# A change to a kernel

A Trainium2 kernel in raw Bass. Each change is traced through the code before it is run; then its result is given, and at the end why.

## The inputs

From the reference program:

~~~python
kernel_name = 'mk_vit_tower_d2_tok_img256_r4_d0c51f'
~~~

The reference program's inputs, by name, type and shape:

~~~text
x: float32 [64, 64, 64, 3]
L0_tok_fc0_w: float32 [3, 64]
L0_tok_fc0_b: float32 [64]
L0_tok_w1r: float32 [4, 64, 64, 16, 16]
L0_tok_w1i: float32 [4, 64, 64, 16, 16]
L0_tok_w2r: float32 [4, 64, 64, 16, 16]
L0_tok_w2i: float32 [4, 64, 64, 16, 16]
L0_tok_pw_w: float32 [4, 64, 64]
L0_tok_pw_b: float32 [4, 64]
L0_tok_gamma: float32 [4, 64]
L0_tok_beta: float32 [4, 64]
L0_tok_fc1_w: float32 [64, 128]
L0_tok_fc1_b: float32 [128]
L0_tok_fc2_w: float32 [128, 1]
L0_tok_fc2_b: float32 [1]
L0_attn_t: float32 [4]
L0_attn_w_qkv: float32 [64, 384]
L0_attn_mem_kv: float32 [2, 4, 32, 4]
L0_attn_w_out: float32 [128, 64]
L0_attn_b_out: float32 [64]
L0_attn_g_out: float32 [64]
L0_attn_g_pre: float32 [64]
L0_ffn_Wg: float32 [8, 64]
L0_ffn_bg: float32 [8]
L0_ffn_W1: float32 [8, 256, 64]
L0_ffn_b1: float32 [8, 256]
L0_ffn_W2: float32 [8, 64, 256]
L0_ffn_b2: float32 [8, 64]
L1_attn_Wq: float32 [64, 64]
L1_attn_bq: float32 [64]
L1_attn_Wk: float32 [64, 64]
L1_attn_bk: float32 [64]
L1_attn_Wv: float32 [64, 64]
L1_attn_bv: float32 [64]
L1_attn_Wo: float32 [64, 64]
L1_attn_bo: float32 [64]
L1_ffn_gate_w: float32 [64, 16]
L1_ffn_gate_b: float32 [16]
L1_ffn_w1: float32 [16, 64, 128]
L1_ffn_b1: float32 [16, 128]
L1_ffn_w2: float32 [16, 128, 64]
L1_ffn_b2: float32 [16, 64]
L1_ffn_gamma: float32 [64]
L1_ffn_beta: float32 [64]
~~~

## The kernel

This version passes the check below. Parts that the changes do not touch are left out, as marked.

~~~python
from contextlib import ExitStack
import numpy as np
import concourse.bass as bass
from concourse import mybir
F32 = mybir.dt.float32
F16 = mybir.dt.float16
ACT = mybir.ActivationFunctionType
ALU = mybir.AluOpType
AX = mybir.AxisListType
P = 128
C = 64
S = 64
PX = S * S
M1, M2 = 16, 16
K1 = 2 * M1
L = 4
CH = 4
NCH = K1 // CH
MC = CH * M2
Q = 4
GI = 2 * Q
BK = 512
EPS = 1e-5
ENGINES = 5
def dft_constants():
    h = np.arange(S)
    k1 = np.concatenate([np.arange(M1), np.arange(S - M1, S)])
    k2 = np.arange(M2)
    w_ang = 2 * np.pi * np.outer(h, k2) / S
    h_ang = 2 * np.pi * np.outer(h, k1) / S
    ga = np.block([[np.cos(h_ang).T, np.sin(h_ang).T], [-np.sin(h_ang).T, np.cos(h_ang).T]]) / S
    ga = ga.reshape(2, 2, M1, 2 * S).transpose(1, 0, 2, 3).reshape(2 * K1, 2 * S)
    fb = np.stack([2 * np.cos(w_ang).T, -2 * np.sin(w_ang).T], 0)
    fb[0, 0], fb[1, 0] = 1.0, 0.0
    fb2 = np.kron(np.eye(2), fb.reshape(2 * M2, S) / S)
    g0 = np.stack([np.kron(np.eye(2), np.cos(h_ang)), np.kron(np.eye(2), -np.sin(h_ang))], 1)
    cs, sn = np.cos(w_ang), np.sin(w_ang)
    part = np.stack([np.stack([cs, -sn], 1), np.stack([sn, cs], 1)], 0)
    f0 = np.einsum("pwrk,ij->pwirjk", part, np.eye(3)).reshape(2, 2, 96, 6 * M2).transpose(2, 0, 1, 3)
    quad = lambda t: np.tile(t, (4, 1))
    fw_q = quad(np.concatenate([np.cos(w_ang), -np.sin(w_ang)], 1).reshape(2, 32, 2 * M2).transpose(1, 0, 2).reshape(32, 4 * M2))
    hc, hs = np.cos(h_ang).reshape(2, 32, K1), np.sin(h_ang).reshape(2, 32, K1)
    gh_q = np.stack([np.stack([hc, -hs], 2), np.stack([hs, hc], 2)], 2)
    gh_q = quad(gh_q.transpose(1, 0, 2, 3, 4).reshape(32, 8 * K1))
    dc = np.zeros((1, K1))
    dc[0, 0] = PX
    consts = {"c_fw_q": fw_q, "c_gh_q": gh_q, "c_ga": np.tile(ga, (2, 1)), "c_fb2": fb2, "c_g0": g0.reshape(P, 4 * K1),
# ... lines 48 to 50 left out
def tower_layout(x, fc0_w, fc0_b, w1r, w1i, w2r, w2i, pw_w):
    x, fc0_w, fc0_b, pw_w, w1r, w1i, w2r, w2i = (
        np.asarray(t) for t in (x, fc0_w, fc0_b, pw_w, w1r, w1i, w2r, w2i))
    B = x.shape[0]
# ... lines 55 to 61 left out
    out["pw_t"] = np.ascontiguousarray(pw_w.transpose(0, 2, 1))
    f = np.zeros((6 * M2 + 1, M2, 2, C), np.float32)
    for ri in range(2):
        for j in range(3):
            for k in range(M2):
                f[(ri * 3 + j) * M2 + k, k, ri] = fc0_w[j]
    f[6 * M2, 0, 0] = fc0_b
    out["fc0_modes"] = f.reshape(6 * M2 + 1, M2, P)
    out["fc0_t"] = np.ascontiguousarray(fc0_w.T)
    out["fc0_b"] = fc0_b
    return out
def build(nc, d, B, out):
    NP, NG = B // 2, B // GI
    MB = 16
    NB = B // MB
    with ExitStack() as ctx:
        def sem(name):
            return ctx.enter_context(nc.semaphore(name))
        def sb(name, shape):
            return ctx.enter_context(nc.sbuf_tensor(name, shape, F32))
        spec_in = nc.dram_tensor("spec_in", [NCH, P, B, MC], F32, kind="Internal").ap()
        spec_out = nc.dram_tensor("spec_out", [M2, P, B * C // 2], F32, kind="Internal").ap()
        y_dram = nc.dram_tensor("y_dram", [NP, P, PX], F32, kind="Internal").ap()
        ident = sb("ident", [P, P])
        fwq = sb("fwq", [P, 4 * M2])
        ghq = sb("ghq", [P, 8 * K1])
        ga = sb("ga", [P, 2 * S])
        fb2 = sb("fb2", [P, 2 * S])
        half = sb("half", [P, P])
# ... lines 91 to 105 left out
        ARENA = 45800
        arena = sb("arena", [P, ARENA])
        def at(off, *shape, parts=P):
            n = int(np.prod(shape))
            assert off + n <= ARENA, (off, shape)
            v = arena[0:parts, off:off + n]
            if len(shape) == 2:
                v = v.rearrange("p (a b) -> p a b", a=shape[0])
            if len(shape) == 3:
                v = v.rearrange("p (a b c) -> p a b c", a=shape[0], b=shape[1])
            if len(shape) == 4:
                v = v.rearrange("p (a b c e) -> p a b c e", a=shape[0], b=shape[1], c=shape[2])
            return v
        banks = ctx.enter_context(nc.psum_tensor("bank", [P, 8, BK], F32))
        bank = [banks[:, i, :] for i in range(8)]
# ... lines 121 to 124 left out
        def phase_end(eng, n):
            eng.sem_inc(waited[eng.engine], 1)
            eng.drain().then_inc(phase_done, 1)
            eng.wait_ge(phase_done, ENGINES * n)
            eng.sem_inc(waited[eng.engine], 1)
# ... lines 130 to 136 left out
        z0 = [at(384 + 256 * u, 256, parts=96) for u in range(2)]
        v0 = at(1024, B, K1, parts=6 * M2 + 1)
        f0m = at(1024 + B * K1, M2, P, parts=6 * M2 + 1)
        f0c = at(1024 + B * K1 + M2 * P, 4, 96, parts=96)
        g0 = at(1024 + B * K1 + M2 * P + 384, P)
        spec0 = [at(8192 + u * NCH * MB * MC, NCH, MB, 2, K1) for u in range(2)]
        assert 1024 + B * K1 + M2 * P + 512 <= 8192
        def sync_spectrum0(sp):
            loads = [(ident[:], "c_ident"), (fwq[:], "c_fw_q"), (ghq[:], "c_gh_q"), (ga[:], "c_ga"),
                     (half[:], "c_half"), (f0m, "fc0_modes"), (f0c, "c_f0"), (g0, "c_g0")]
            for dst, name in loads:
                sp.dma_start(dst, d[name]).then_inc(const_loaded, 16)
            for u in range(2):
                sp.dma_start(fb2[u * C:(u + 1) * C, :], d["c_fb2"]).then_inc(const_loaded, 16)
            sp.dma_start(v0[6 * M2:6 * M2 + 1, :, :],
                         d["c_dc"].rearrange("a (b k) -> a b k", b=1).to_broadcast([1, B, K1])).then_inc(const_loaded, 16)
            sp.wait_ge(zeroed, 3)
            for u in range(2):
                half_p = slice(u * C, (u + 1) * C)
                sp.dma_start(fc0b[half_p, :], d["fc0_b"].rearrange("(c a) -> c a", a=1)).then_inc(const_loaded, 16)
                sp.dma_start(fc0t[half_p, C * u:C * u + 3], d["fc0_t"]).then_inc(const_loaded, 16)
# ... lines 158 to 167 left out
        N_CONST = 16 * (9 + 2 + 10 + 3)
        def tensor_spectrum0(pe):
# ... lines 170 to 191 left out
            with pe.Fori(0, NB) as t:
                for k in range(M2):
                    pe.wait_ge(fc0_copied, t * M2 + (k + 1))
                    pe.matmul(bank[4 + k % 4][:], f0m[:, k, :],
                              v0[:, bass.ds(t * MB, MB), :].rearrange("p b k -> p (b k)"),
                              start=True, stop=True).then_inc(fc0_done, 1)
        def vector_spectrum0(dve):
# ... lines 199 to 203 left out
            for u in range(2):
                half_p = slice(u * C, (u + 1) * C)
                dve.tensor_copy(wst[half_p, :], bank[0][half_p, u * C:(u + 1) * C]).then_inc(pw0_copied, 1)
            dve.tensor_tensor(pwb[:], bank[1][:, 0:1], pwb[:], ALU.add).then_inc(pw0_copied, 1)
# ... lines 208 to 214 left out
            with dve.Fori(0, NB // 2 if NB > 1 else 1) as t:
                for u in range(2 if NB > 1 else 1):
                    for k in range(M2):
                        dve.wait_ge(fc0_done, t * (2 * M2) + (u * M2 + k + 1))
                        if k == 0:
                            dve.wait_ge(spec0_free, t * 2 + (u + 1))
# ... lines 221 to 223 left out
        def scalar_spectrum0(act):
            act.sem_inc(spec0_free, 2)
            for t in range(NB):
                act.wait_ge(fc0_copied, 4 + M2 * (t + 1))
                act.dma_start(spec_in[:, :, t * MB:(t + 1) * MB, :].rearrange("h p b m -> p h (b m)"),
                              spec0[t % 2].rearrange("p h b m k -> p h (b m k)")).then_inc(spec0_stored, 16)
                act.wait_ge(spec0_stored, 16 * (t + 1))
                act.sem_inc(spec0_free, 1)
        def gpsimd_spectrum0(pool):
            pool.memset(fc0t[:], 0.0).then_inc(zeroed, 1)
            pool.memset(pw[:], 0.0).then_inc(zeroed, 1)
            pool.memset(bn[:], 0.0).then_inc(zeroed, 1)
# ... lines 236 to 241 left out
        HB = C // 2
# ... lines 243 to 245 left out
        USES = [len(range(u, NCH, 3)) for u in range(3)]
        def third(l, c):
            return l * (USES[c % 3] * 16) + (c // 3 * 16 + 16)
        def sync_mix(sp, l, first):
            def load(c):
                u = c % 3
                if c > 2:
                    sp.wait_ge(mix_done, (l * NCH + c) * 2 - 4)
                sp.dma_start(s_sb[u][:, 0], spec_in[c]).then_inc(s_loaded[u], 16)
                sp.dma_start(w_sb[u], d["w_modes"][l, c]).then_inc(w_loaded[u], 16)
            def store(c):
                for v in range(2):
                    sp.wait_ge(mixed_turned, (l * NCH + c) * 8 + (4 * v + 12))
                    sp.dma_start(spec_out[2 * c + v], m_sb[c % 2][v].rearrange("p b o -> p (b o)")).then_inc(mixed_stored[c % 2], 16)
            for c in range(3):
                load(c)
            for u in range(2):
                half_p = slice(u * C, (u + 1) * C)
                for dst, name in ((gamma, "gamma"), (beta, "beta")):
                    sp.dma_start(dst[half_p, :], d[name][l].rearrange("(c a) -> c a", a=1)).then_inc(layer_loaded, 16)
# ... lines 266 to 294 left out
        def scalar_mix(act, l, first):
            if first:
                act.sem_inc(mixed_stored[0], 16 * 2)
                act.sem_inc(mixed_stored[1], 16 * 2)
            for c in range(NCH):
                u = c % 3
                act.wait_ge(s_loaded[u], third(l, c))
                act.activation(s_sb[u][0:C, 1], s_sb[u][C:P, 0], ACT.Copy).then_inc(imag_up, 1)
# ... lines 303 to 305 left out
            def rotate(c):
                u = c % 3
                dve.wait_ge(s_loaded[u], third(l, c))
                dve.sem_inc(waited[dve.engine], 1)
                dve.tensor_copy(s_sb[u][C:P, 1], s_sb[u][0:C, 0]).then_inc(real_down, 1)
                dve.wait_ge(imag_up, l * NCH + (c + 1))
                dve.tensor_scalar(s_sb[u][C:P, 0], s_sb[u][C:P, 0], -1.0, None, ALU.mult).then_inc(imag_negated, 1)
# ... lines 313 to 325 left out
        h_ready = sem("h_ready")
        rows_done, rows_turned = sem("rows_done"), sem("rows_turned")
        y_done, y_copied, y_seen = sem("y_done"), sem("y_copied"), sem("y_seen")
        y_stored = [sem("y_stored_even"), sem("y_stored_odd")]
# ... lines 330 to 334 left out
        O1 = 7 * PX
        grp = [at(O1 + v * HB * GI * M2, M2, GI, HB) for v in range(2)]
        O1 += C * GI * M2
        RP = S // 2
        ROW2 = RP * S
        a2 = [[at(O1 + (2 * u + par) * C * RP, C, RP) for par in range(2)] for u in range(2)]
        O1 += 4 * C * RP
        hpx = lambda v: v.rearrange("p (h x) -> p h x", h=2)
        by_half = lambda v: v.rearrange("p (v h x) -> p v h x", v=2, h=2)
        LEAD = 4
        CHAN = (slice(0, C), slice(C, P))
        FREQ = (slice(C, P), slice(0, C))
        h_zeroed, filled = sem("h_zeroed"), [sem(f"filled{u}") for u in range(2)]
        def sync_inverse(sp, l, first):
            if first:
                sp.sem_inc(grp_free, 1)
                for u in range(2):
                    sp.sem_inc(y_stored[u], 16)
                for v in range(2):
                    sp.sem_inc(in_loaded[v], NP * 16)
            def load_group(g, i):
                if g > 1 and i == 0:
                    sp.wait_ge(grp_free, l * NG + g)
                k2 = slice(i * M2 // Q, (i + 1) * M2 // Q)
                sp.dma_start(grp[g % 2][:, k2].rearrange("p m b o -> p m (b o)"),
                             spec_out[k2, :, g * (GI * HB):(g + 1) * (GI * HB)].rearrange("m p x -> p m x")).then_inc(grp_loaded[g % 2], 16)
            def load_half(p, v):
                if p > 0:
                    sp.wait_ge(h_ready, (l * NP + p) * 4 + (2 * v - 2))
                sp.dma_start(yin[v].rearrange("p h x -> p (h x)"), y_dram[p][:, v * ROW2:(v + 1) * ROW2]).then_inc(in_loaded[v], 16)
            def load_x(p):
                if p > 1:
                    sp.wait_ge(y_done, p * 4 + 4)
                for par in range(2):
                    sp.dma_start(hin[p % 2][par][C * par:C * par + 3, :],
                                 d["x_pair"][p, 3 * par:3 * par + 3, :]).then_inc(x_loaded[p % 2], 16)
            for i in range(Q):
                load_group(0, i)
            if first:
                sp.wait_ge(h_zeroed, 4)
            for p in range(NP):
                if first:
                    load_x(p)
                else:
                    for v in range(2):
                        load_half(p, v)
                if p // Q + 1 < NG:
                    load_group(p // Q + 1, p % Q)
        def fill_basis(eng, u):
            for par in range(2):
                eng.tensor_copy(hin[u][par][FREQ[par]].rearrange("p (h r x) -> p h r x", h=2, r=RP),
                                hpx(fb2[FREQ[par], :]).unsqueeze(2).to_broadcast([C, 2, RP, S])).then_inc(filled[u], 1)
        def gpsimd_inverse(pool, l, first):
            for par in range(2):
                pool.tensor_copy(a2[1][par][CHAN[par]], wst[CHAN[par], :].unsqueeze(2).to_broadcast([C, C, RP])).then_inc(filled[1], 1)
        def tensor_inverse(pe, l, first):
            if first:
                pe.sem_inc(y_done, 8)
            def rows(p):
                n, q = l * NP + p, p % Q
                if q == 0:
                    pe.wait_ge(grp_loaded[p // Q % 2], l * (NG // 2 * 64) + (p // Q // 2 * 64 + 64))
                pe.wait_ge(rows_turned, n * 8 + 8)
                pe.sem_inc(waited[pe.engine], 1)
                for r in range(2):
                    for v in range(2):
                        for par in range(2):
                            k_p = slice(v * C, (v + 1) * C)
                            mm = pe.matmul(bank[2 * v + r][FREQ[par], :], ga[k_p, r * S:(r + 1) * S],
                                           grp[p // Q % 2][k_p, :, par * Q + q, :], start=True, stop=True,
                                           tile_position=(v * C, (1 - par) * C))
                mm.then_inc(rows_done, 1)
                if q == Q - 1:
                    pe.wait_ge(rows_done, n + 1)
                    pe.sem_inc(grp_free, 1)
            def columns(p, T):
                n, u = l * NP + p, p % 2
                if T == 0 and first:
                    pe.wait_ge(x_loaded[u], p // 2 * 32 + 32)
                if T % 2 == 0 and not first:
                    pe.wait_ge(h_ready, n * 4 + (T + 2))
                if T == 0:
                    pe.wait_ge(rows_turned, n * 8 + 16)
                    if p == 1:
                        pe.wait_ge(filled[1], (l + 1) * 4)
                pe.wait_ge(y_copied, n * 4 + (T + 1))
                pe.sem_inc(waited[pe.engine], 1)
                for j in range(8):
                    rp = 8 * T + j
                    for par in range(2):
                        mm = pe.matmul(hpx(bank[4 + T % 2 * 2 + j // 4][CHAN[par], :])[:, :, j % 4 * S:(j % 4 + 1) * S],
                                       a2[p % 2][par][:, :, rp], hpx(hin[u][par])[:, :, rp * S:(rp + 1) * S], start=True, stop=True)
                mm.then_inc(y_done, 1)
            pe.wait_ge(filled[0], (l + 1) * 4)
            rows(0)
            for p in range(NP):
                if p < NP - 1:
                    rows(p + 1)
                for T in range(4):
                    columns(p, T)
            pe.wait_ge(bn_step, l * BN_STEPS + 2)
            pe.wait_ge(y_copied, (l + 1) * (NP * 4) + 2)
            pe.matmul(bank[0][:, 0:1], half[:], bn[:, 0:1], start=True, stop=True).then_inc(bn_sum, 1)
            pe.wait_ge(bn_step, l * BN_STEPS + 4)
            pe.matmul(bank[1][:, 0:1], half[:], bn[:, 4:5], start=True, stop=True).then_inc(bn_sum, 1)
        BN_STEPS = 8
        def scalar_inverse(act, l, first):
            if first:
                act.sem_inc(y_copied, 2)
                act.sem_inc(h_ready, 4 * NP)
            def gelu(s):
                p, v, par = s // 4, s // 2 % 2, s % 2
                u = p % 2
                if first or p >= NP:
                    return
                if par == 0:
                    act.wait_ge(in_loaded[v], l * (NP * 16) + (p * 16 + 16))
                    act.sem_inc(waited[act.engine], 1)
                px = slice(v * (ROW2 // 2), (v + 1) * (ROW2 // 2))
                act.activation(hpx(hin[u][par][CHAN[par]])[:, :, px], yin[v][CHAN[par]], ACT.Gelu, bias=shift[CHAN[par], :], scale=scale[CHAN[par], :]).then_inc(h_ready, 1)
            def y_out(p, T):
                n, u = l * NP + p, p % 2
                if T == 0:
                    act.wait_ge(y_stored[u], l * (NP // 2 * 16) + (p // 2 * 16 + 16))
                    act.wait_ge(y_seen, n * 8 + 8)
                act.wait_ge(y_done, n * 4 + (T + 9))
                y = by_half(yout[u])[:, T // 2, :, T % 2 * BK:T % 2 * BK + BK].rearrange("p h (b x) -> p b h x", b=2)
                act.activation(y, banks[:, 4 + T % 2 * 2:6 + T % 2 * 2, :].rearrange("p b (h x) -> p b h x", h=2), ACT.Identity,
                               bias=pwb[:]).then_inc(y_copied, 1)
                if T == 3:
                    act.wait_ge(y_copied, n * 4 + 6)
                    act.dma_start(y_dram[p], yout[u]).then_inc(y_stored[u], 16)
            for par in range(2):
                act.activation(a2[0][par][CHAN[par]], wst[CHAN[par], :].unsqueeze(2).to_broadcast([C, C, RP]),
                               ACT.Copy).then_inc(filled[0], 1)
            for i in range(LEAD):
                gelu(i)
            for p in range(NP):
                for T in range(4):
                    y_out(p, T)
                    gelu(p * 4 + T + LEAD)
            for u in range(2):
                act.wait_ge(y_stored[u], l * (NG * 32) + (NG * 32 + 16))
            act.wait_ge(bn_step, l * BN_STEPS + 5)
            act.sem_inc(waited[act.engine], 1)
            act.activation(bn[:, 6:7], bn[:, 5:6], ACT.Sqrt).then_inc(bn_root, 1)
        def vector_inverse(dve, l, first):
            if first:
                dve.sem_inc(rows_turned, 8)
                dve.sem_inc(y_seen, 16)
            def turn(p, i):
                n = l * NP + p
                v, half_c, par = i // 4, i // 2 % 2, i % 2
                if i == 0:
                    dve.wait_ge(rows_done, n + 1)
                    dve.wait_ge(y_done, n * 4 + 4)
                c0 = half_c * 16
                dve.transpose(a2[p % 2][par][FREQ[par], v * 32 + c0:v * 32 + c0 + 16, :],
                              banks[FREQ[par], 2 * v:2 * v + 2, :].rearrange("p r (k c) -> p c r k", k=M2)[:, c0:c0 + 16]
                              ).then_inc(rows_turned, 1)
            def moments(p, t):
                T, h = t // 2, t % 2
                if h == 0:
                    dve.wait_ge(y_copied, (l * NP + p) * 4 + (T + 3))
                dve.bn_stats(stats[:, p * 48 + 6 * t:p * 48 + 6 * t + 6],
                             by_half(yout[p % 2])[:, T // 2, h, T % 2 * BK:T % 2 * BK + BK]).then_inc(y_seen, 1)
            if first:
                for u in range(2):
                    for par in range(2):
                        dve.memset(hin[u][par][CHAN[par]], 0.0).then_inc(h_zeroed, 1)
            fill_basis(dve, 0)
            for i in range(8):
                turn(0, i)
            fill_basis(dve, 1)
            for p in range(NP):
                if p < NP - 1:
                    for i in range(8):
                        turn(p + 1, i)
                for t in range(8):
                    moments(p, t)
            base = l * BN_STEPS
            dve.wait_ge(y_seen, (l + 1) * (NP * 8) + 16)
            dve.sem_inc(waited[dve.engine], 1)
            dve.bn_aggr(bn[:, 0:2], stats[:]).then_inc(bn_step, 1)
            dve.wait_ge(bn_step, base + 1)
            dve.tensor_copy(bn[:, 2:3], bn[:, 0:1]).then_inc(bn_step, 1)
            dve.wait_ge(bn_sum, l * 2 + 1)
            dve.tensor_tensor(bn[:, 3:4], bn[:, 0:1], bank[0][:, 0:1], ALU.subtract).then_inc(bn_step, 1)
            dve.wait_ge(bn_step, base + 3)
            dve.scalar_tensor_tensor(out=bn[:, 4:5], in0=bn[:, 3:4], scalar=bn[:, 3:4], in1=bn[:, 1:2],
                                     op0=ALU.mult, op1=ALU.add).then_inc(bn_step, 1)
            dve.wait_ge(bn_sum, l * 2 + 2)
            dve.tensor_scalar(bn[:, 5:6], bank[1][:, 0:1], EPS, None, ALU.add).then_inc(bn_step, 1)
            dve.wait_ge(bn_root, l + 1)
            dve.reciprocal(bn[:, 7:8], bn[:, 6:7]).then_inc(bn_step, 1)
            dve.wait_ge(bn_step, base + 6)
            dve.tensor_tensor(scale[:], bn[:, 7:8], gamma[:], ALU.mult).then_inc(bn_step, 1)
            dve.wait_ge(bn_step, base + 7)
            dve.tensor_tensor(bn[:, 8:9], scale[:], bank[0][:, 0:1], ALU.mult).then_inc(bn_step, 1)
            dve.wait_ge(bn_step, base + 8)
            dve.tensor_tensor(shift[:], beta[:], bn[:, 8:9], ALU.subtract).then_inc(stat_taken, 1)
            dve.wait_ge(stat_taken, l + 1)
            dve.sem_inc(waited[dve.engine], 1)
        f_loaded = [sem(f"f_loaded{i}") for i in range(Q)]
        f_ready, px_turned = sem("f_ready"), sem("px_turned")
        wdft_done, wdft_turned, hdft_done, hdft_turned = (
            sem("wdft_done"), sem("wdft_turned"), sem("hdft_done"), sem("hdft_turned"))
        spec_stored = [sem("spec_stored_even"), sem("spec_stored_odd")]
        hf = [at(q * PX, PX) for q in range(Q)]
        FO = Q * PX
        CQ = 8
        hT = [at(FO + u * PX, 2, S, 32) for u in range(2)]
        t1 = [at(FO + 2 * PX + u * 2048, 4, 2, CQ, 32) for u in range(2)]
        xs = [at(FO + 2 * PX + 4096 + u * 4096, NCH, GI, 2, K1) for u in range(2)]
        QUAD = [slice(32 * i, 32 * i + 32) for i in range(4)]
        def sync_forward(sp, lf):
            def load(F, g, q):
                sp.wait_ge(px_turned, (F * Q + q) * 4 + 4)
                sp.dma_start(hf[q], y_dram[g * Q + q]).then_inc(f_loaded[q], 16)
            def store(F, g):
                sp.wait_ge(hdft_turned, F * (2 * Q) + (2 * Q + 2))
                sp.dma_start(spec_in[:, :, g * GI:(g + 1) * GI, :].rearrange("h p b m -> p h (b m)"),
                             xs[g % 2].rearrange("p h b m k -> p h (b m k)")).then_inc(spec_stored[g % 2], 16)
            for g in range(NG):
                for q in range(Q):
                    load(lf * NG + g, g, q)
                    if q == 2 and g >= 2:
                        store(lf * NG + (g - 2), g - 2)
            for g in (NG - 2, NG - 1):
                store(lf * NG + g, g)
            for u in range(2):
                sp.wait_ge(spec_stored[u], lf * (NG // 2 * 16) + (NG // 2 * 16 + 16))
            sp.sem_inc(waited[sp.engine], 1)
        def tensor_forward(pe, lf):
            def w_dft(n, q):
                pe.wait_ge(px_turned, n * 4 + (4 * Q + 4))
                pe.wait_ge(wdft_turned, n * 2 + 2)
                pe.sem_inc(waited[pe.engine], 1)
                for s in range(2):
                    for g in range(4):
                        for c in range(4):
                            mm = pe.matmul(bank[g][QUAD[c], :], fwq[QUAD[g], s * 32:(s + 1) * 32],
                                           hT[q % 2][QUAD[g], s, :, c * CQ:(c + 1) * CQ],
                                           start=(s == 0), stop=(s == 1), tile_position=(32 * g, 32 * c))
                        if s == 1:
                            mm.then_inc(wdft_done, 1)
            def h_dft(n, q):
# ... lines 582 to 584 left out
                for k in range(4):
                    hh, ri = k // 2, k % 2
                    for j in range(4):
                        ro, v = j // 2, j % 2
                        col = (k * 2 + ro) * K1
                        for c in range(4):
                            mm = pe.matmul(bank[4 + c][QUAD[j], 0:256], ghq[QUAD[c], col:col + K1],
                                           t1[q % 2][QUAD[c], v:4:2, hh, :, ri * M2:(ri + 1) * M2],
                                           start=(k == 0), stop=(k == 3), tile_position=(32 * c, 32 * j))
                mm.then_inc(hdft_done, 1)
            def group(F, first):
                for q in range(Q):
                    n = F * Q + q
                    w_dft(n, q)
                    if q > 0 or not first:
                        h_dft(n - 1, (q - 1) % Q)
# ... lines 601 to 604 left out
        def scalar_forward(act, lf):
            for g in range(NG):
                for q in range(Q):
                    act.wait_ge(f_loaded[q], lf * (NG * 16) + (g * 16 + 16))
                    for v in range(4):
                        x = hf[q][:, v * 2 * BK:(v + 1) * 2 * BK]
                        act.activation(x, x, ACT.Gelu, bias=shift[:], scale=scale[:]).then_inc(f_ready, 1)
        def vector_forward(dve, lf):
            def px_turn(p, v):
                dve.wait_ge(f_ready, lf * (NP * 4) + (p * 4 + v + 1))
                row = v % 2 * 32 + v // 2 * 16
                dve.transpose(hT[p % 2][:, :, row:row + 16, :].rearrange("p s h c -> p h s c"),
                              hf[p % Q][:, v * 2 * BK:(v + 1) * 2 * BK].rearrange("p (h s x) -> p h s x", h=16, s=2)).then_inc(px_turned, 1)
            def w_turn(p, i):
                dve.wait_ge(wdft_done, lf * (NP * 4) + (p * 4 + 2 * i + 2))
                dve.transpose(t1[p % 2][:, 2 * i:2 * i + 2].rearrange("p g a c h -> p (g a) c h"),
                              banks[:, 2 * i:2 * i + 2, :].rearrange("p b (a h c) -> p (b a) c h", a=2, c=CQ)).then_inc(wdft_turned, 1)
            def h_turn(p):
                g, q = p // Q, p % Q
                dve.wait_ge(hdft_done, lf * NP + (p + 1))
                if q == 0:
                    dve.wait_ge(spec_stored[g % 2], lf * (NG // 2 * 16) + (g // 2 * 16 + 16))
                for b in range(2):
                    dve.transpose(xs[g % 2][:, :, b * Q + q, :, :],
                                  banks[:, 4:8, b * 128:(b + 1) * 128].rearrange("p q (c k) -> p k q c", c=CQ)).then_inc(hdft_turned, 1)
            for p in range(NP + 2):
# ... lines 631 to 633 left out
                for i in range(2):
                    if 0 < p <= NP:
                        w_turn(p - 1, i)
                    if i == 1 and p > 1:
                        h_turn(p - 2)
                    if p < NP:
# ... lines 640 to 644 left out
        NB_G = 8
        NB_F = 3
        HO = FO
# ... lines 648 to 652 left out
        RG = GI * 8
        TB = 8
        STEPS = Q * TB
        LAG = 3
        def sync_head(sp):
            for g in range(NG):
                for q in range(Q):
                    if g > 0:
                        sp.wait_ge(fc1_done, (g - 1) * STEPS + q * TB + TB)
                    sp.dma_start(hf[q], y_dram[g * Q + q]).then_inc(e_loaded[q], 16)
                if g == 1:
                    sync_load_weights(sp)
        def tensor_head(pe):
            pe.wait_ge(fc2_ready, 2)
            def first(n):
                g, q, t = n // STEPS, n // TB % Q, n % TB
                pe.wait_ge(e_ready, (g * Q + q) * 2 + t // 4 + 1)
                if n >= NB_F:
                    pe.wait_ge(fc1_gelu, n - NB_F + 1)
                for par in range(2):
                    half_p = slice(par * C, (par + 1) * C)
                    mm = pe.matmul(bank[2 * (n % NB_F) + par], fc1[half_p, :], hf[q][half_p, t * BK:(t + 1) * BK],
                                   start=True, stop=True)
                mm.then_inc(fc1_done, 1)
            def second(n):
                g, w = n // STEPS, n % STEPS // 2
                pe.wait_ge(fc1_gelu, n + 2)
                if w == 0 and g > 1:
                    pe.wait_ge(tok_ready, g - 1)
                for j in range(4):
                    par, t2 = j // 2, j % 2
                    row = w // 4 * 4 + w % 2 * 2 + w // 2 % 2
                    mm = pe.matmul(bank[6 + g % 2][32 * j:32 * j + 32, :], win[:, 31 - row:63 - row],
                                   gb[(n + t2) % NB_G][:, par * BK:(par + 1) * BK], start=(w == 0), stop=(w == 15),
                                   tile_position=(0, 32 * j))
                mm.then_inc(fc2_used, 1)
            for n in range(NG * STEPS + LAG):
                if n < NG * STEPS:
                    first(n)
                if n % 2 == 1 and n >= LAG:
                    second(n - LAG)
        def scalar_head(act):
            def gelu(n, v):
                g, q = n // Q, n % Q
                if v == 0:
                    act.wait_ge(e_loaded[q], g * 16 + 16)
                x = hf[q][:, v * 2048:(v + 1) * 2048]
                act.activation(x, x, ACT.Gelu, bias=shift[:], scale=scale[:]).then_inc(e_ready, 1)
            def hidden(n):
                act.wait_ge(fc1_done, n + 1)
                if n >= NB_G:
                    act.wait_ge(fc2_used, (n - NB_G) // 2 + 1)
                k = n % NB_F
                act.activation(gb[n % NB_G], banks[:, 2 * k:2 * k + 2, :].rearrange("p a b -> p (a b)"), ACT.Gelu,
                               bias=fc1b[:]).then_inc(fc1_gelu, 1)
            for v in range(2):
                gelu(0, v)
            for n in range(NG * STEPS):
                hidden(n)
                if n % TB in (2, 5) and n // TB + 1 < NP:
                    gelu(n // TB + 1, (n % TB - 2) // 3)
        def vector_head(dve):
            dve.memset(win, 0.0).then_inc(fc2_ready, 1)
            dve.wait_ge(fc2_ready, 1)
            dve.tensor_copy(win[:, 31:32], fc2[:]).then_inc(fc2_ready, 1)
            for g in range(NG):
                dve.wait_ge(fc2_used, g * (STEPS // 2) + STEPS // 2)
                if g > 1:
                    dve.wait_ge(tok_stored[g % 2], g // 2 * 64)
                dve.tensor_scalar(tokb[g % 2], bank[6 + g % 2], fc2b[:], None, ALU.add).then_inc(tok_ready, 1)
        def gpsimd_head(pool, tok):
            rows = tok.rearrange("(g a w t) x -> g a t w x", g=NG, a=2, t=2)
            for g in range(NG):
                pool.wait_ge(tok_ready, g + 1)
                for j in range(4):
                    pool.dma_start(rows[g, j // 2, j % 2], tokb[g % 2][32 * j:32 * j + 16, :]).then_inc(tok_stored[g % 2], 16)
            for u in range(2):
                pool.wait_ge(tok_stored[u], NG // 2 * 64)
        tok = nc.dram_tensor("tok", [B * S, S], F32, kind="Internal").ap().rearrange("(a r) x -> a (r x)", r=GI)
        NT = B * S // P
        TG = NT // 4
        HD, HEADS, MEM = 32, 4, 4
        HID = HEADS * HD
# ... lines 736 to 741 left out
        TO = HO + 2 * BK
# ... lines 743 to 771 left out
        def steps(*names):
            return {n: i + 2 for i, n in enumerate(names)}, len(names)
        def over_c(v):
            return v.unsqueeze(2).to_broadcast([P, NT, C])
        def row4(v, n=4, w=C):
            return v.unsqueeze(1).to_broadcast([v.shape[0], n, w])
        def sync_load_tokens(sp):
            sp.dma_start(h_tok, tok.rearrange("a (r x) -> (a r) x", r=GI).rearrange("(t p) c -> p t c", p=P)).then_inc(tok_loaded, 16)
# ... lines 780 to 810 left out
        N_TAIL = 16 * (6 + 4 + 2 + 16 + 4 + 3 + 2 + 4)
        LN, NLN = steps("sum", "mean", "centre", "square", "sumsq", "var", "root", "inverse", "scale")
# ... lines 813 to 830 left out
        def scalar_norm(act, k):
            act.wait_ge(ln_step, k * NLN + LN["var"])
            act.activation(red[:, 4, :], red[:, 3, :], ACT.Sqrt).then_inc(ln_step, 1)
        RMS, NRMS = steps("square", "sumsq", "root", "floor", "inverse", "scale")
        def vector_rms(dve, k, src):
            base = k * NRMS
            dve.tensor_tensor(sq, src, src, ALU.mult).then_inc(rms_step, 1)
            dve.wait_ge(rms_step, base + RMS["square"])
            dve.tensor_reduce(red[:, 2, :], sq, AX.X, ALU.add).then_inc(rms_step, 1)
            dve.wait_ge(rms_step, base + RMS["root"])
            dve.tensor_scalar(red[:, 5, :], red[:, 4, :], 1e-12, None, ALU.max).then_inc(rms_step, 1)
            dve.wait_ge(rms_step, base + RMS["floor"])
            dve.reciprocal(red[:, 6, :], red[:, 5, :]).then_inc(rms_step, 1)
            dve.wait_ge(rms_step, base + RMS["inverse"])
            dve.tensor_scalar(red[:, 7, :], red[:, 6, :], float(C) ** 0.5, None, ALU.mult).then_inc(rms_step, 1)
            dve.wait_ge(rms_step, base + RMS["scale"])
        def scalar_rms(act, k):
            act.wait_ge(rms_step, k * NRMS + RMS["sumsq"])
            act.activation(red[:, 4, :], red[:, 2, :], ACT.Sqrt).then_inc(rms_step, 1)
        A, NA = steps("xr", "xn", "turn", "xT", "proj", "k_max", "k_top", "k_sub", "k_exp", "k_sum", "k_inv", "kT", "kT_copy",
# ... lines 851 to 854 left out
        def lanes(*shape, parts=P):
            n, start = int(np.prod(shape)), next_free[0]
            next_free[0] += 2 * n
            return [at(start + u * n, *shape, parts=parts) for u in range(2)]
# ... lines 859 to 870 left out
        SCALE = HD ** -0.5
        def tensor_attention(pe):
            with pe.Fori(0, TG // 2) as r:
                def at_(u, s):
                    pe.wait_ge(attn_step[u], r * NA + A[s])
                    pe.sem_inc(waited[pe.engine], 1)
# ... lines 877 to 916 left out
        def scalar_attention(act):
            with act.Fori(0, TG // 2) as r:
                at_ = lambda u, s: act.wait_ge(attn_step[u], r * NA + A[s])
                for u in range(2):
                    at_(u, "turn")
                    act.activation(xTs[u], lane_bank[u][0][0:C, :], ACT.Copy).then_inc(attn_step[u], 1)
                for u in range(2):
# ... lines 924 to 1020 left out
        ME = (E0, E1)
        HT = (2, 1)
        T_, NTS = steps("m1", "eq1", "rk1", "top1", "oh1", "keep", "rest", "low", "m2", "eq2", "rk2", "top2", "oh2",
                        "diff", "p", "p1", "r1", "r2", "c1", "c2", "comb")
        W = work
# ... lines 1026 to 1036 left out
        comb_dram = [nc.dram_tensor(f"comb{m}", [(E0, E1)[m], TG * BK], F32, kind="Internal").ap() for m in range(2)]
# ... lines 1038 to 1043 left out
        FREE = (0, 2, 3, 4)
        def tensor_gate(pe, m):
            E = ME[m]
            def turn(g):
                if g > 3:
                    pe.wait_ge(x_copied, m * TG + g - 3)
                for t in range(4):
                    for a in range(2):
                        mm = pe.matmul(bank[FREE[g % 4]][a * C:(a + 1) * C, t * P:(t + 1) * P], x_tok[:, g * 4 + t, :], ident[:],
                                       start=True, stop=True, tile_position=(0, a * C))
                mm.then_inc(x_turned, 1)
            def scores(g):
                pe.wait_ge(x_copied, m * TG + g + 1)
                for t in range(4):
                    mm = pe.matmul(bank[1][:, (g * 4 + t) * E:(g * 4 + t + 1) * E], xT2[0:C, g, t * P:(t + 1) * P], wg[m],
                                   start=True, stop=True)
                mm.then_inc(score_done, 1)
            pe.wait_ge(w1_ready, 6)
            pe.wait_ge(ones_set, 1 + 2 * m)
            for g in range(3):
                turn(g)
            for g in range(TG):
                if g + 3 < TG:
                    turn(g + 3)
                scores(g)
        def tensor_comb(pe, m):
            pe.wait_ge(top_step, m * NTS + T_["comb"])
            for g in range(TG):
                if g > 3:
                    pe.wait_ge(c_copied, m * TG + g - 3)
                for t in range(4):
                    mm = pe.transpose(bank[FREE[g % 4]][0:ME[m], t * P:(t + 1) * P], comb[:, g * 4 + t, 0:ME[m]], ident[:])
                mm.then_inc(c_turned, 1)
        def scalar_gate(act, m):
            for g in range(TG):
                act.wait_ge(x_turned, m * TG + g + 1)
                act.activation(xT2[:, g, :], bank[FREE[g % 4]], ACT.Copy).then_inc(x_copied, 1)
        def scalar_comb(act, m):
            for g in range(TG):
                act.wait_ge(c_turned, m * TG + g + 1)
                act.activation(combT[0:ME[m], g, :], bank[FREE[g % 4]][0:ME[m], :], ACT.Copy).then_inc(c_copied, 1)
        def sync_comb(sp, m):
            pairs = PAIRS[m]
            by_pair = comb_dram[m].rearrange("(p a) n -> a p n", a=2)
            def store(g):
                sp.wait_ge(c_copied, m * TG + g + 1)
                sp.dma_start(comb_dram[m][:, g * BK:(g + 1) * BK], combT[0:ME[m], g, :]).then_inc(comb_stored[g], 16)
            def load(g):
                sp.wait_ge(comb_stored[g], (m + 1) * 16)
                if g > 1:
                    sp.wait_ge(x_scaled, m * TG * PAIRS[0] + (g - 1) * pairs)
                for h in range(2):
                    part = slice(h * pairs // 2, (h + 1) * pairs // 2)
                    for a in range(2):
                        sp.dma_start(combB[g % 2][a * C:(a + 1) * C, part],
                                     by_pair[a:a + 1, part, g * BK:(g + 1) * BK].to_broadcast([C, pairs // 2, BK])
                                     ).then_inc(comb_loaded[g % 2][h], 16)
# ... lines 1101 to 1108 left out
        def vector_ones(dve, m):
            if m == 1:
                dve.tensor_scalar(x63, x_tok[:, :, C - 1], 1.0, None, ALU.mult).then_inc(ones_set, 1)
                dve.wait_ge(ones_set, 2)
            dve.memset(x_tok[:, :, C - 1:C], 1.0).then_inc(ones_set, 1)
        def vector_top2(dve, m):
            E = ME[m]
# ... lines 1116 to 1123 left out
            def pick(s, one, i, n):
                then(dve.tensor_reduce(tp[:, i, :], s, AX.X, ALU.max))
                at_("m" + n)
                then(dve.tensor_tensor(one, s, e(tp[:, i, :]), ALU.is_equal))
                at_("eq" + n)
                then(dve.tensor_tensor(w, one, rk, ALU.mult))
                at_("rk" + n)
                then(dve.tensor_reduce(tp[:, 2, :], w, AX.X, ALU.max))
                at_("top" + n)
                then(dve.tensor_tensor(one, w, e(tp[:, 2, :]), ALU.is_equal))
                at_("oh" + n)
# ... lines 1135 to 1156 left out
        def scalar_top2(act, m):
            act.wait_ge(top_step, m * NTS + T_["diff"])
            act.activation(tp[:, 4, :], tp[:, 3, :], ACT.Exp).then_inc(top_step, 1)
        ST = 8
        NST = TG * ST
        PAIRS = (4, 8)
        AHEAD = 2
        def pair_of(m, i):
            return m * TG * PAIRS[0] + i // HT[m]
        def last_step(k):
            return 2 * k + 2 if k < TG * PAIRS[0] else NST + k - TG * PAIRS[0] + 1
        def gpsimd_weights(pool):
            pool.wait_ge(tail_loaded, N_TAIL)
            for m in range(2):
                pool.tensor_tensor(wg[m][0:C - 1], wg[m][0:C - 1], wg63[m][0:C - 1], ALU.subtract).then_inc(w1_ready, 1)
                for a in range(2):
                    rows = slice(a * C, a * C + C - 1)
                    pool.tensor_tensor(w1[m][rows], w1[m][rows], w63[m][rows], ALU.subtract).then_inc(w1_ready, 1)
        def tensor_experts(pe, m):
            E, H = ME[m], HT[m]
            first_pair, pairs = m * TG * PAIRS[0], TG * PAIRS[m]
            n0, g0 = m * NST, m * TG
            def hidden(i):
                n, k = n0 + i, pair_of(m, i)
                pe.wait_ge(x_scaled, k + 1)
                if n > 1:
                    pe.wait_ge(relu_done[n % 2], n // 2)
                for a in range(2):
                    half_p = slice(a * C, (a + 1) * C)
                    mm = pe.matmul(bank[2 + n % 2 * 2 + a], w1[m][half_p, i % ST, :], xe[k % 3][half_p, :], start=True, stop=True)
                mm.then_inc(hid_done, 1)
            def second(i):
                n, G = n0 + i, i // ST
                if i % ST == 0 and g0 + G > 1:
                    pe.wait_ge(ysum_copied, g0 + G - 1)
                pe.wait_ge(relu_done[n % 2], n // 2 + 1)
                for a in range(2):
                    mm = pe.matmul(bank[6 + G % 2][a * C:(a + 1) * C, :], w2[m][:, (i % ST // H * 2 + a) * H + i % H, :],
                                   hid[n % 4][:, a * BK:(a + 1) * BK], start=(i % ST == 0), stop=(a == 1 and i % ST == ST - 1),
                                   tile_position=(0, a * C))
                mm.then_inc(ex_used, 1)
            def bias(G):
                pe.matmul(bank[6 + G % 2][0:C, :], b2[m], combT[0:E, G, :], start=False, stop=True,
                          tile_position=(0, 0)).then_inc(y_sum, 1)
            def turn_y(G):
                pe.wait_ge(ysum_copied, g0 + G + 1)
                if g0 + G > 0:
                    pe.wait_ge(ysum_taken, g0 + G)
                for t in range(4):
                    mm = pe.matmul(bank[1][:, t * C:(t + 1) * C], yT[:, t * P:(t + 1) * P], fold_y, start=True, stop=True)
                mm.then_inc(ysum_turned, 1)
            pe.wait_ge(c_copied, g0 + TG)
            for i in range(NST + 2):
                G, S_ = i // ST, i % ST
                if i < NST:
                    hidden(i)
                if i >= 2:
                    second(i - 2)
                    if (i - 2) % ST == ST - 1:
                        bias((i - 2) // ST)
                if S_ == 4 and G > 0:
                    turn_y(G - 1)
            turn_y(TG - 1)
        def scalar_experts(act, m):
            H = HT[m]
            first_pair, pairs = m * TG * PAIRS[0], TG * PAIRS[m]
            n0, g0 = m * NST, m * TG
            def copy_y(G):
                act.wait_ge(y_sum, g0 + G + 1)
                if g0 + G > 0:
                    act.wait_ge(ysum_turned, g0 + G)
                act.activation(yT, bank[6 + G % 2], ACT.Copy).then_inc(ysum_copied, 1)
            for i in range(NST):
                G, S_, n = i // ST, i % ST, n0 + i
                if n % 2 == 0:
# ... lines 1232 to 1234 left out
                    act.activation(hid[n % 4], banks[:, 2:4, :].rearrange("p a b -> p (a b)"), ACT.Relu).then_inc(relu_done[0], 1)
                if S_ == 2 and G > 0:
                    copy_y(G - 1)
            copy_y(TG - 1)
        def vector_experts(dve, m):
            E, H = ME[m], HT[m]
            first_pair, pairs = m * TG * PAIRS[0], TG * PAIRS[m]
            n0, g0 = m * NST, m * TG
            def scale_x(k):
                G, p = (k - first_pair) // PAIRS[m], (k - first_pair) % PAIRS[m]
                h = p // (PAIRS[m] // 2)
                if p % (PAIRS[m] // 2) == 0:
                    dve.wait_ge(comb_loaded[G % 2][h], (m * TG // 2 + G // 2) * 32 + 32)
                if k >= 3:
                    dve.wait_ge(hid_done, last_step(k - 3))
                dve.tensor_tensor(xe[k % 3], xT2[:, G, :], combB[G % 2][:, p, :], ALU.mult).then_inc(x_scaled, 1)
            def take_y(G):
                dve.wait_ge(ysum_turned, g0 + G + 1)
                dve.tensor_scalar(o_tok[:, G * 4:G * 4 + 4, :], bank[1][:, 0:4 * C].rearrange("p (t c) -> p t c", t=4),
                                  1.0, None, ALU.mult).then_inc(ysum_taken, 1)
# ... lines 1255 to 1257 left out
            for i in range(NST):
                G, S_, n = i // ST, i % ST, n0 + i
                k = pair_of(m, i) + AHEAD
                if i % H == 0 and k < first_pair + pairs:
                    scale_x(k)
                if n % 2 == 1:
# ... lines 1264 to 1266 left out
                    dve.tensor_scalar(hid[n % 4], banks[:, 4:6, :].rearrange("p a b -> p (a b)"), 0.0, None, ALU.max).then_inc(relu_done[1], 1)
                if S_ == 5 and G > 0:
                    take_y(G - 1)
            take_y(TG - 1)
        F, NF = steps("xg", "turn", "xT", "proj", "qT", "kT", "v", "zero_sum", "zero_test", "mask", "score", "s_max", "s_sub", "s_exp",
# ... lines 1272 to 1282 left out
        def tensor_self(pe):
            with pe.Fori(0, TG // 2) as r:
                def at_(u, s):
                    pe.wait_ge(self_step[u], r * NF + F[s])
                    pe.sem_inc(waited[pe.engine], 1)
# ... lines 1288 to 1301 left out
                for u in range(2):
                    at_(u, "mask")
                    for b in range(GI):
                        hp = slice(b % 2 * C, (b % 2 + 1) * C)
                        mm = pe.matmul(lane_bank[u][1][hp, b // 2 * C:(b // 2 + 1) * C], qT1[u][:, b * S:(b + 1) * S], kT1[u][:, b * S:(b + 1) * S],
                                       start=True, stop=True)
# ... lines 1308 to 1323 left out
        def scalar_self(act):
            with act.Fori(0, TG // 2) as r:
                at_ = lambda u, s: act.wait_ge(self_step[u], r * NF + F[s])
                for u in range(2):
                    at_(u, "turn")
                    act.activation(xTs[u], lane_bank[u][0][0:C, :], ACT.Copy).then_inc(self_step[u], 1)
                for u in range(2):
# ... lines 1331 to 1392 left out
        def tail_sync(sp):
            sync_load_tokens(sp)
            for m in range(2):
                sync_comb(sp, m)
            sp.wait_ge(fin_step, 6)
            sp.dma_start(out.rearrange("(t p) c -> p t c", p=P), h_tok).then_inc(out_stored, 16)
            sp.wait_ge(out_stored, 16)
        def tail_tensor(pe):
            pe.wait_ge(tok_loaded, 16)
            pe.wait_ge(tail_loaded, N_TAIL)
            tensor_attention(pe)
            for m in range(2):
                if m == 1:
                    tensor_self(pe)
                tensor_gate(pe, m)
                tensor_comb(pe, m)
                tensor_experts(pe, m)
# ... lines 1410 to 1453 left out
        TOWER = 3 * L
# ... lines 1455 to 1546 left out
def pair_layout(w, b):
    E, _, H = w.shape
    t = np.concatenate([w[:, :C - 1], b[:, None, :]], 1).reshape(E // 2, 2, C, H // P, P).transpose(1, 2, 0, 3, 4)
    last = w[:, C - 1].reshape(E // 2, 2, H // P, P).transpose(1, 0, 2, 3)
    return np.ascontiguousarray(t.reshape(2 * C, 8, P)), np.ascontiguousarray(last.reshape(2, 8 * P))
def kernel(x, **inputs):
# ... lines 1553 to 1571 left out
    E, H, _ = W1.shape
# ... lines 1573 to 1588 left out
    d = {k: nc.dram_tensor("in_" + k, a.shape, F32, kind="ExternalInput").ap() for k, a in arrays.items()}
    B = x.shape[0]
    out = nc.dram_tensor("out", [B * S, S], F32, kind="ExternalOutput").ap()
# ... lines 1592 to 1595 left out
~~~

## The check

Each version is built for the chip and then run in the instruction-level simulator with its race detector on. The run must end, and the outputs must be finite and agree with the reference within bounds. A version can fail by a data race, a semaphore race, a deadlock, NaN or inf, wrong values, a read of memory that it has not written, or a refusal by the build. The simulator fills memory that was never written with NaN and refuses most reads of bytes that still belong to an earlier tile. The race detector takes semaphore waits and drains, with what follows from them, as order. Queue order serves between TensorE's matmuls and transposes, except in the row-tile case below; on another engine it does not order a compute instruction's write after an earlier compute instruction's read, whatever the distance. It also counts as data races, when nothing orders them, two engines on one PSUM bank and 32-partition quadrant, reads included; two matmuls from different row tiles of one tiling mode into one bank and quadrant; and two Pool instructions in which different Q7 cores both read or both write the same 16 partitions, the cores being counted from each operand's start partition. A wait on an engine's compute instruction covers its earlier compute instructions. Most reads of SBUF or PSUM bytes last written under another tensor's name are refused, padding included.

## Change 1, to the kernel above

~~~diff
--- before.py
+++ after.py
@@ -390,22 +390,23 @@
         def tensor_inverse(pe, l, first):
             if first:
                 pe.sem_inc(y_done, 8)
-            def rows(p):
+            def rows(p, hc):
                 n, q = l * NP + p, p % Q
-                if q == 0:
+                c16 = slice(16 * hc, 16 * hc + 16)
+                if q == 0 and hc == 0:
                     pe.wait_ge(grp_loaded[p // Q % 2], l * (NG // 2 * 64) + (p // Q // 2 * 64 + 64))
-                pe.wait_ge(rows_turned, n * 8 + 8)
+                pe.wait_ge(rows_turned, n * 8 + (4 * hc + 4))
                 pe.sem_inc(waited[pe.engine], 1)
                 for r in range(2):
                     for v in range(2):
                         for par in range(2):
                             k_p = slice(v * C, (v + 1) * C)
-                            mm = pe.matmul(bank[2 * v + r][FREQ[par], :], ga[k_p, r * S:(r + 1) * S],
-                                           grp[p // Q % 2][k_p, :, par * Q + q, :], start=True, stop=True,
+                            mm = pe.matmul(bank[2 * v + r][FREQ[par], :].rearrange("p (k c) -> p k c", k=M2)[:, :, c16],
+                                           ga[k_p, r * S:(r + 1) * S], grp[p // Q % 2][k_p, :, par * Q + q, c16], start=True, stop=True,
                                            tile_position=(v * C, (1 - par) * C))
                 mm.then_inc(rows_done, 1)
-                if q == Q - 1:
-                    pe.wait_ge(rows_done, n + 1)
+                if q == Q - 1 and hc == 1:
+                    pe.wait_ge(rows_done, n * 2 + 2)
                     pe.sem_inc(grp_free, 1)
             def columns(p, T):
                 n, u = l * NP + p, p % 2
@@ -426,12 +427,13 @@
                                        a2[p % 2][par][:, :, rp], hpx(hin[u][par])[:, :, rp * S:(rp + 1) * S], start=True, stop=True)
                 mm.then_inc(y_done, 1)
             pe.wait_ge(filled[0], (l + 1) * 4)
-            rows(0)
+            for hc in range(2):
+                rows(0, hc)
             for p in range(NP):
-                if p < NP - 1:
-                    rows(p + 1)
                 for T in range(4):
                     columns(p, T)
+                    if T < 2 and p < NP - 1:
+                        rows(p + 1, T)
             pe.wait_ge(bn_step, l * BN_STEPS + 2)
             pe.wait_ge(y_copied, (l + 1) * (NP * 4) + 2)
             pe.matmul(bank[0][:, 0:1], half[:], bn[:, 0:1], start=True, stop=True).then_inc(bn_sum, 1)
@@ -484,9 +486,10 @@
                 dve.sem_inc(y_seen, 16)
             def turn(p, i):
                 n = l * NP + p
-                v, half_c, par = i // 4, i // 2 % 2, i % 2
+                half_c, v, par = i // 4, i // 2 % 2, i % 2
+                if i % 4 == 0:
+                    dve.wait_ge(rows_done, n * 2 + (half_c + 1))
                 if i == 0:
-                    dve.wait_ge(rows_done, n + 1)
                     dve.wait_ge(y_done, n * 4 + 4)
                 c0 = half_c * 16
                 dve.transpose(a2[p % 2][par][FREQ[par], v * 32 + c0:v * 32 + c0 + 16, :],
@@ -507,10 +510,10 @@
                 turn(0, i)
             fill_basis(dve, 1)
             for p in range(NP):
-                if p < NP - 1:
-                    for i in range(8):
-                        turn(p + 1, i)
                 for t in range(8):
+                    if t < 4 and t % 2 == 0 and p < NP - 1:
+                        for i in range(4):
+                            turn(p + 1, 2 * t + i)
                     moments(p, t)
             base = l * BN_STEPS
             dve.wait_ge(y_seen, (l + 1) * (NP * 8) + 16)
~~~

### Trace

1. The diff, hunk by hunk.
- Hunk 1, `rows`: gains `hc`; output and `grp` operand are cut to `c16`; PSUM banks 0 to 3; the `rows_turned` wait becomes `n * 8 + (4 * hc + 4)`; `rows_done` rises twice per pair; `grp_loaded` is waited at `hc == 0`, `grp_free` raised at `hc == 1`.
- Hunk 2, `tensor_inverse` loop: `rows(0, 0)`, `rows(0, 1)`, then `rows(p + 1, T)` after `columns(p, T)` for T = 0, 1.
- Hunk 3, `turn`: `half_c` becomes the slow index; waits `rows_done >= n * 2 + (half_c + 1)` at i = 0 and 4; reads banks 0 to 3, writes `a2`.
- Hunk 4, `vector_inverse` loop: turns 0 to 3 of pair p + 1 go before `moments(p, 0)`, turns 4 to 7 before `moments(p, 2)`.

2. Shapes and coverage. HB = 32, M2 = 16, so a bank row of 512 is `(k c)` = 16 × 32. The output is 64 partitions × 16 × 16 fp32, in runs of 16 at step 32, within one bank. `grp[..][k_p, :, par * Q + q, c16]` is 64 × 16 × 16, the same 256 elements. Output in PSUM, operands in SBUF, both legal for TensorE. Does the second `start=True` destroy the first half? The Trainium skill, page "PSUM — Partial Sum Buffer", states that the first-matmul flag clears written-bits and leaves the data. Every matmul here is `start=True, stop=True`, so nothing accumulates and both halves keep their values. The `turn` for `half_c` reads `[:, c0:c0 + 16]` of c, the columns that `rows(p, half_c)` wrote.

3. Banks and quadrants. `rows(p, hc)` writes `bank[2 * v + r][FREQ[par]]` for v, r, par in {0, 1}: banks 0 to 3, partitions 64 to 127 and 0 to 63, so all four quadrants, for either hc. `turn(p, i)` reads `banks[FREQ[par], 2 * v:2 * v + 2, :]`. With the new indices: i = 0 reads banks 0, 1 on partitions 64 to 127; i = 1 banks 0, 1 on 0 to 63; i = 2, 3 banks 2, 3. The two halves differ in columns only. The Trainium skill, page "PSUM — Partial Sum Buffer", states that two engines on one bank and quadrant collide even at disjoint columns, and the check counts that as a data race.

4. Semaphore values, l = 0, p = 0, n = 0. `dve.sem_inc(rows_turned, 8)` sets 8. In general turn(n, i) brings `rows_turned` to 8n + 9 + i.
- `rows(0, 0)` waits `rows_turned >= 4`: met by the preload. Its last matmul gives `rows_done` = 1.
- `rows(0, 1)` waits `rows_turned >= 8`: met by the preload as well. Its eight matmuls follow at once and give `rows_done` = 2.
- `turn(0, 0)` waits `rows_done >= 1` and `y_done >= 4`, the latter met by `pe.sem_inc(y_done, 8)`. Turns 0 to 3 then read banks 0 to 3 and raise `rows_turned` to 9..12.
- `turn(0, 4)` waits `rows_done >= 2`.

5. Is anything placed between `rows(0, 1)` and turns 0 to 3 of pair 0? On TensorE the waits before it are `filled[0] >= 4`, `grp_loaded`, and `rows_turned >= 8`. `filled[0]` counts two ScalarE copies and `fill_basis(dve, 0)`, which precede the turns. To follow turn 3, `rows(0, 1)` would need `rows_turned >= 12`; it asks for 8. On VectorE, to follow `rows(0, 1)`, turn 0 would need `rows_done >= 2`; it asks for 1. So the write to `bank[0][64:128]`, columns c = 16..31, and the read of `banks[64:128, 0:2]`, columns c = 0..15, are unordered in both directions. This is two engines on one bank and quadrant, in the first pair of layer 0, whichever engine runs first.

6. Second trip, n = 1. TensorE order: `columns(0, 0)`, `rows(1, 0)`, `columns(0, 1)`, `rows(1, 1)`. `columns(0, 0)` waits `rows_turned >= 16`, all turns of pair 0, so `rows(1, 0)` (own wait 12) is ordered behind them. `rows(1, 1)` waits 16; turns 0 to 3 of pair 1 give 17..20. Does `columns(0, 1)` supply the order? It waits `y_copied >= 2`, the preload, which says nothing of VectorE. The same conflict recurs.

7. Middle and last trips. For n = 5: `rows(5, 1)` waits 48, while turns 0 to 3 of pair 5 give 49..52. `columns(4, 1)` waits `y_copied >= 18`, that is `y_out(3, 3)`. The `y_seen` wait in `y_out(3, 0)` is 32, the moments of pair 1 given the preload of 16, long before these turns. For the last pair N = l·NP + NP − 1 the wait is 8N + 8 against 8N + 12 needed. Each trip falls four short.

8. Layer boundary. `rows(0, 0)` of layer l waits 8n + 4, only half of the previous pair's turns. `columns(NP - 1, 0)` of the previous layer waited 8(n − 1) + 16 = 8n + 8 earlier on the same engine, which covers all eight.

9. `a2` reuse. `turn(p + 1, 0)` writes `a2[(p + 1) % 2]`, last read by `columns(p - 1, 3)`. `columns(n, T)` brings `y_done` to 4n + T + 9, so `columns(p - 1, 3)` gives 4p + 8. The wait is 4(p + 1) + 4 = 4p + 8, exact. Turns 4 to 7 sit behind that same wait on the VectorE sequencer. The reader `columns(p + 1, 0)` waits 8(p + 1) + 16, the count after turn 7.

10. Deadlock? Turns 0 to 3 of p + 1 need `rows(p + 1, 0)`, behind `columns(p, 0)`, which needs the turns of p, issued in the previous trip. `moments(p, 0)` needs `y_copied >= 4p + 3`, from `y_out(p, 0)`, which needs `columns(p, 0)` and `y_seen >= 8p + 8`, the moments of p − 2. Turns 4 to 7 need `rows(p + 1, 1)`, behind `columns(p, 1)`, which needs `y_out(p - 1, 3)`; that depends on no later VectorE work. For p = 1, `filled[1] >= 4` comes from `fill_basis(dve, 1)` ahead of the loop. All waits point backwards, so the chain advances.

11. `grp_free`. At q = 3, hc = 1 the wait `rows_done >= n * 2 + 2` is 8 for n = 3, the count after eight calls of `rows`. One increment per group remains, and `load_group` waits `l * NG + g` as before. `grp_loaded` is waited before the first reader of each group. `rows_done` has TensorE as its only source, whose matmuls complete in order according to the Trainium skill, page "TensorE: Matmul & The Clock Gate".

12. Weighing. Counts, coverage, `a2`, `grp` and progress all close. The strided matmul output fits one bank and gives no printed ground for a refusal. The fault of step 5 rests on missing order, not on timing, so it holds on every schedule, and it is met at the first pair of the first inverse phase, ahead of its repeats in steps 6 and 7. The forecast is a data race: the matmuls of `rows(0, 1)` against the transposes `turn(0, 0..3)` on PSUM banks 0 to 3.

Verdict before the run: it fails with a data race (chance of passing: 3 in 100).

### Result

The version failed with a data race.

~~~text
PsumBankConflict: PSUM bank conflict (core 0): DVE READ(bank) and the earlier PE WRITE(bank) both use PSUM bank 0, partitions 64-95, and nothing orders them: the earlier instruction is PE instruction #1291 and engine DVE is only synchronized with PE instructions through #1290.
Prior Instruction I-2700 :  PE Matmult out=[dt.float32@bank_set+262160:[[4096, 64], [32, 16], [1, 16]]] in=[dt.float32@arena_set+28688:[[45800, 64], [256, 16], [1, 16]], dt.float32@ga_set:[[128, 64], [1, 64]]] start_tensor_calc=True stop_tensor_calc=True tile_size=(64, 64) tile_position=(0, 64) 
Current Instruction I-18517 : DVE StreamTranspose wait:S[y_done]>=4 out=[dt.float32@arena_set+2968064:[[45800, 64], [1, 512]]] in=[dt.float32@bank_set+262144:[[4096, 64], [1, 16], [32, 32]]]  update:S[rows_turned]++1
~~~

## Trying a fix

Step 5 found this fault. The message's earlier write, PE instruction #1291, starts 16 fp32 past the transpose's read in bank 0, partitions 64-95: it belongs to `rows(0, 1)`, while DVE's `turn(0, 0)` is synchronized only through #1290, the end of `rows(0, 0)`. `rows_turned` is waited four short.

~~~diff
--- before.py
+++ after.py
@@ -396,5 +396,5 @@
                 if q == 0 and hc == 0:
                     pe.wait_ge(grp_loaded[p // Q % 2], l * (NG // 2 * 64) + (p // Q // 2 * 64 + 64))
-                pe.wait_ge(rows_turned, n * 8 + (4 * hc + 4))
+                pe.wait_ge(rows_turned, n * 8 + (4 * hc + 8))
                 pe.sem_inc(waited[pe.engine], 1)
                 for r in range(2):
~~~

`rows(p, 0)` now waits `8n + 8`, all turns of the pair before, and `rows(p, 1)` waits `8n + 12`, turns 0 to 3 of its own pair. Those turns need only `rows(p, 0)`, `columns(p - 2, 3)` and earlier moments, all ahead on TensorE or fed by work ahead, so no cycle forms. Both halves stay split between the columns. What remains is a second fault hidden behind the first, in the strided output or a left-out line; it weighs little. Chance of passing: 90 in 100.

The patched version passed the check.

The run confirms that `8n + 8` and `8n + 12` order the halves against the turns and that the chain ends; the patched version was not run on a chip. The patch cures the fault: TensorE and VectorE now alternate on banks 0 to 3. The wait of `8n + 12` does the work; the raise to `8n + 8` at `hc == 0` adds no order, because an earlier wait in `columns` already gives it (steps 6 and 8). It gives up the overlap of `rows(n, 1)` with turns 0 to 3. Asking `rows_done >= n * 2 + 2` at `turn(p, 0)` is another place, untested.

## Why change 1 failed

The rule is the one cited in step 3: two engines on one bank and quadrant need an order, even at disjoint columns.

Before the change one `rows(p)` wrote whole banks. Its `rows_turned` wait, `n * 8 + 8`, covered every turn of the previous pair, and the turns' `rows_done >= n + 1` covered every write.

A chip can meet this fault too (not run): by the page cited in step 3, overlap in time raises `PSUM_COLLISION`, status 1004, with mostly wrong reads.

The trace in hindsight. Steps 3 and 5 decided it, and both hold. One detail of step 10 is wrong: `fill_basis(dve, 1)` gives only two of the four counts of `filled[1]`, and the two copies in `gpsimd_inverse` give the rest. Those copies wait on no turn in the printed lines, so the conclusion about progress stands.

The repeats of steps 6 and 7 (16 against 20, 48 against 52) are the same fault and were not reported; the patched version removes them, its wait for `rows(n, 1)` being 8n + 12. The doubt in the try about the strided matmul output is settled for the build, which accepted it, and the patched version's pass bears out its values.

The deciding waits are all printed; that `first` holds at l = 0 (step 4) and the order of the layers (step 8) are taken from left-out lines.

To carry over. When a matmul stage is split by columns of a PSUM bank so that one half is written while the other is read, check that each write is ordered, before or after, against every read of that bank and quadrant by another engine, counting the semaphore's preload; disjoint columns give no separation.
